# A change to a kernel

A Trainium2 kernel in raw Bass. Each change is traced through the code before it is run; then its result is given, and at the end why.

## The inputs

From the reference program:

~~~python
kernel_name = 'mk_prb_d2_jaxref_r8_19a2d9'
~~~

The reference program's inputs, by name, type and shape:

~~~text
L0_attn_x: float32 [8, 512, 128]
L0_attn_w_in: float32 [384, 128]
L0_attn_b_in: float32 [384]
L0_attn_w_out: float32 [128, 128]
L0_attn_b_out: float32 [128]
L0_ffn_weight_q: int8 [128, 128]
L0_ffn_weight_scale: float32 [128]
L0_ffn_bias: float32 [128]
L1_attn_Wk: float32 [128, 128]
L1_attn_bk: float32 [128]
L1_attn_Wq: float32 [128, 128]
L1_attn_bq: float32 [128]
L1_attn_Wv: float32 [128, 128]
L1_attn_bv: float32 [128]
L1_ffn_norm_scale: float32 [128]
L1_ffn_w_router: float32 [8, 128]
L1_ffn_w_up: float32 [8, 512, 128]
L1_ffn_w_down: float32 [8, 128, 256]
~~~

## The kernel

This version passes the check below. Parts that the changes do not touch are left out, as marked.

~~~python
from contextlib import ExitStack
import concourse.bass as bass
from concourse import mybir
F32 = mybir.dt.float32
BF16 = mybir.dt.bfloat16
I32 = mybir.dt.int32
U32 = mybir.dt.uint32
ALU = mybir.AluOpType
ACT = mybir.ActivationFunctionType
AX = mybir.AxisListType
P = 128
NB = 8
T = 512
NT = T // P
H = 16
HD = P // H
HG = 4
# ... lines 18 to 36 left out
def ahead(u, first):
    if first and u < UNITS // 2:
        return [(1 + u // 2, v) for v in ((4, 5), (6, 7), (0, 1), (2, 3))[u]]
# ... lines 40 to 46 stand in the diff
        return ctx.enter_context(nc.sbuf_tensor(name, shape, dt))
    def sem(name):
        return ctx.enter_context(nc.semaphore(name))
# ... lines 50 to 52 left out
    wq = sb("wq", [P, P], BF16)
    b_col = sb("b_col", [P, 2])
    bq_col = sb("bq_col", [P, 1])
    bv_row = sb("bv_row", [P, P])
    ws_row = sb("ws_row", [P, P])
# ... lines 58 to 64 stand in the diff
    mhalf = sb("mhalf", [P, NT])
    xb = sb("xb", [P, NT, P])
    stats = sb("stats", [P, NT, 6])
# ... lines 68 to 83 left out
    xnT = [sb(f"xnT{i}", [P, T]) for i in range(2)]
# ... lines 85 to 97 left out
    ctxT = sb("ctxT", [P, T])
    x1s = sb("x1s", [P, NT, P])
    A = [ctx.enter_context(nc.psum_tensor(f"A{i}", [P, 512], F32)) for i in range(2)]
    SB = [ctx.enter_context(nc.psum_tensor(f"SB{i}", [P, 2, 512], F32)) for i in range(2)]
    PV = ctx.enter_context(nc.psum_tensor("PV", [P, 512], F32))
# ... lines 103 to 115 stand in the diff
     dve_rec, dve_ctx, dve_x1,
     act_bq, act_xnT, act_xqT, act_qf, act_q1, act_q2, act_kf, act_k1, act_k2, act_exp, act_pv, act_mT, act_ctxT,
     pe_xnT, pe_q, pe_k, pe_xqT, pe_ffn, pe_v, pe_A, pe_B, pe_PV, pe_mT, pe_ctx, pe_ctxT, pe_out) = (
# ... lines 119 to 130 left out
    def _(sp):
        def wait(sem, value):
            sp.wait_ge(sem, value)
            if not isinstance(value, int):
                sp.sem_inc(sp_passed)
        xv = x.rearrange("b (i p) d -> b p i d", p=P)
        x1v = x1_dram.rearrange("b (i p) d -> b p i d", p=P)
        def load_x(g):
            sp.dma_start(xb[:], xv[g]).then_inc(dma_x, 16)
# ... lines 140 to 143 left out
        def load_q(g, pg):
            wait(dma_pq, 16 * (g + 1))
            for par in range(2):
                for n, count, part in QRUNS:
                    r0 = 64 * par + HD * n
                    src = parts_dram[g, 0, part].rearrange("(b d a) t -> b d (a t)", b=2, d=HD)[par]
                    sp.dma_start(Qs[pg][r0:r0 + count * HD, :, :].rearrange("r a t -> r (a t)"),
                                 src.unsqueeze(0).to_broadcast([count, HD, H // 2 * T])).then_inc(dma_stack, 16)
                r0 = 64 * par + MROW
                sp.dma_start(Qs[pg][r0:r0 + 2, :, :], Qs[pg][r0 + 2:r0 + 4, :, :]).then_inc(dma_stack, 16)
        def load_k(g, pg):
            wait(dma_pk, 16 * (g + 1))
            for par in range(2):
                for n, count in KRUNS:
                    r0 = 64 * par + HD * n
                    src = parts_dram[g, 1].rearrange("s (b d a) t -> b s d (a t)", b=2, d=HD)[par, 0:count]
                    heads = Ks[pg][r0:r0 + count * HD, par * H // 2:(par + 1) * H // 2, :]
                    sp.dma_start(heads.rearrange("r a t -> r (a t)"), src).then_inc(dma_stack, 16)
# ... lines 162 to 169 left out
        sp.dma_start(xb[:], xv[0]).then_inc(dma_x, 16)
        sp.dma_start(w_in[:], w_inT).then_inc(dma_w, 16)
        sp.dma_start(w_out[:], w_outT).then_inc(dma_w, 16)
        sp.dma_start(wq8[:], wqT).then_inc(dma_w, 16)
        sp.dma_start(b_col[:], b_in[0:2 * P].rearrange("(c p) -> p c", p=P),
                     allow_slow_non_contiguous=True).then_inc(dma_w, 16)
        for row, src in ((bv_row, b_in[2 * P:3 * P]), (ws_row, wscale), (bo_row, b_out), (fb_row, fbias)):
            sp.dma_start(row[:], src.partition_broadcast(P)).then_inc(dma_w, 16)
# ... lines 178 to 195 left out
        def body(b, p, first, last):
# ... lines 197 to 211 left out
            if not first:
                wait(dve_x1, b)
                sp.dma_start(x1v[b - 1], x1s[:]).then_inc(dma_x1, 16)
            place_max(STEPS * b + 3, 3, p)
            if not last:
                store_parts(b + 2, 0)
                place_max(STEPS * b + 4, 0, o)
                store_parts(b + 2, 1)
# ... lines 220 to 225 stand in the diff
        sp.dma_start(x1v[NB - 1], x1s[:]).then_inc(dma_x1, 16)
# ... lines 227 to 232 stand in the diff
            pool.wait_ge(sem, value)
            if not isinstance(value, int):
                pool.sem_inc(pool_passed)
        pool.memset(ident[:], 0.0).then_inc(pool_const, 1)
        pool.memset(ident16[:], 0.0).then_inc(pool_const, 1)
        pool.memset(mask_lo[:], 0.0).then_inc(pool_const, 1)
        pool.memset(mask_hi[:], 0.0).then_inc(pool_const, 1)
        pool.memset(mhalf[:], -0.5).then_inc(pool_const, 1)
        wait(pool_const, 5)
        for m in (ident, ident16):
            pool.affine_select(out=m[:], in_=m[:], compare_op=ALU.not_equal, fill=1.0, base=0,
                               pattern=[[-1, P]], channel_multiplier=1).then_inc(pool_const, 1)
        pool.affine_select(out=mask_lo[:], in_=mask_lo[:], compare_op=ALU.is_ge, fill=NEG, base=0,
                           pattern=[[1, P]], channel_multiplier=-1).then_inc(pool_const, 1)
        pool.affine_select(out=mask_hi[:], in_=mask_hi[:], compare_op=ALU.is_ge, fill=NEG, base=0,
                           pattern=[[-1, P]], channel_multiplier=1).then_inc(pool_const, 1)
# ... lines 249 to 253 left out
        def rstd_of(g):
            wait(dve_ag, NT * (g + 1))
            pool.tensor_scalar(veps[:], mv[:, :, 1], 1e-5, None, ALU.add).then_inc(pool_ve, 1)
            wait(pool_ve, g + 1)
            pool.tensor_tensor(rstd[:], veps[:], mhalf[:], ALU.pow).then_inc(pool_rs, 1)
        def base_x(g):
# ... lines 260 to 262 left out
            pool.tensor_tensor(base0[:], xb[:], xn[:], ALU.add).then_inc(pool_b0, 1)
# ... lines 264 to 280 left out
        def base_ffn(g):
# ... lines 282 to 285 left out
            pool.tensor_tensor(base2[:], base1[:], ffn[:], ALU.add).then_inc(pool_b2, 1)
# ... lines 287 to 292 left out
        def third(g, which):
            tile, r, done, second, last = ((qp, rq, pool_q3, act_q2, dma_pq), (kp, rk, pool_k3, act_k2, dma_pk))[which]
            wait(second, g + 1)
            if not (isinstance(g, int) and g == 0):
                wait(last, 16 * g)
            pool.tensor_tensor(tile[:, 2, :], r[:], tile[:, 1, :], ALU.subtract).then_inc(done, 1)
        def masks(b, hg, kt):
            wait(act_exp, SLOTS * b + UNITS * hg + 2 * kt + 2)
            if kt > 0:
                blk = Pb[:, kt, :, 0:P]
                pool.affine_select(out=blk, in_=blk, compare_op=ALU.is_ge, fill=0.0, base=0,
                                   pattern=[[0, HG], [1, P]], channel_multiplier=-1).then_inc(pool_mask, 1)
            if kt < NT - 1:
                w = window(kt)[1]
                blk = Pb[:, kt, :, w - P:w]
                pool.affine_select(out=blk, in_=blk, compare_op=ALU.is_ge, fill=0.0, base=0,
                                   pattern=[[0, HG], [-1, P]], channel_multiplier=1).then_inc(pool_mask, 1)
# ... lines 310 to 320 left out
        wait(dve_const, 2)
# ... lines 322 to 335 left out
        def body(b, p, first, last):
            g = b + 2
            for u in range(SLOTS):
# ... lines 339 to 358 left out
                    if u == 30:
                        base_ffn(g)
# ... lines 361 to 366 stand in the diff
        SC = float(HD) ** -0.5
        act.activation(bq_col[:], b_col[:, 0:1], ACT.Copy, scale=SC).then_inc(act_bq, 1)
        def evac_xnT(g, pg):
            act.wait_ge(pe_xnT, g + 1)
            act.activation(xnT[pg][:], misc[:], ACT.Copy).then_inc(act_xnT, 1)
# ... lines 372 to 399 left out
        def exp(b, u):
# ... lines 401 to 453 left out
    def _(dve):
        def bn(g, tiles):
            dve.wait_ge(dma_x, 16 * (g + 1))
            for i in tiles:
                nc.vector.bn_stats(stats[:, i, :], xb[:, i, :]).then_inc(dve_bn, 1)
# ... lines 459 to 464 left out
        def norm(g, tiles):
# ... lines 466 to 470 left out
            for i in tiles:
                nc.vector.tensor_scalar(xn[:, i, :], xb[:, i, :], mv[:, i, 0:1], rstd[:, i:i + 1],
                                        ALU.subtract, ALU.mult).then_inc(dve_xn, 1)
# ... lines 474 to 476 left out
        def scales(g):
# ... lines 478 to 480 left out
            nc.vector.tensor_scalar(xscale[:], amax[:], 1e-6, 1.0 / 127.0, ALU.max, ALU.mult).then_inc(dve_xs, 1)
            dve.wait_ge(dve_xs, g + 1)
            nc.vector.reciprocal(xrec[:], xscale[:]).then_inc(dve_xr, 1)
        def ffn_out(g, tiles):
# ... lines 485 to 488 left out
            for i in tiles:
                nc.vector.scalar_tensor_tensor(ffn[:, i, :], misc[:, i * P:(i + 1) * P], xscale[:, i:i + 1],
                                               ws_row[:], ALU.mult, ALU.mult).then_inc(dve_ffn, 1)
        def evac_v(g, pg):
            dve.wait_ge(pe_v, g + 1)
            if isinstance(g, int) and g == 0:
                dve.wait_ge(dve_const, 6)
            elif not (isinstance(g, int) and g == 1):
                dve.wait_ge(pe_PV, STEPS * NT * (g - 1))
            nc.vector.tensor_tensor(Va[pg][:, :, :, 0:HD], misc[:].rearrange("p (i h d) -> p i h d", i=NT, d=HD),
                                    bv_row[:].rearrange("p (h d) -> p h d", d=HD).unsqueeze(1)
                                    .to_broadcast([P, NT, H, HD]), ALU.add).then_inc(dve_v, 1)
# ... lines 501 to 506 left out
        def max_parts(step, par):
# ... lines 508 to 510 left out
            src = mneg[:, par, :].rearrange("p (q a b) -> p q b a", a=2, b=2)
            dst = mp[:, par, :, :].rearrange("p q (b s a) -> p q b s a", b=2, s=2)
            nc.vector.tensor_copy(dst[:, :, :, 0, :], src).then_inc(dve_mp, 1)
            dve.wait_ge(dve_mp, 2 * step + 1)
            nc.vector.tensor_tensor(dst[:, :, :, 1, :], src, dst[:, :, :, 0, :], ALU.subtract).then_inc(dve_mp, 1)
# ... lines 516 to 599 left out
    def _(pe):
# ... lines 601 to 694 left out
        pe.wait_ge(pool_const, 9)
        pe.wait_ge(dma_w, 16 * NCONST)
        pe.wait_ge(dve_const, 1)
# ... lines 698 to 701 left out
        pe.wait_ge(dve_const, 1)
# ... lines 703 to 772 left out
NE = 8
HID = 256
TOPK = 2
TOKENS = NB * T
# ... lines 777 to 797 stand in the diff
    dest_i = sb("dest_i", [P, NT * TOPK], I32)
    dest = sb("dest", [P, NT * TOPK])
    part_i = sb("part_i", [P, 1], I32)
    part_f = sb("part_f", [P, 1])
    tile_i = sb("tile_i", [1, NTILES], I32)
    tile_f = sb("tile_f", [1, NTILES])
    nine_i = sb("nine_i", [1, NE + 1], I32)
# ... lines 805 to 811 stand in the diff
    rstd = sb("l1_rstd", [P, NT])
    xn = [sb(f"l1_xn{i}", [P, NT, P]) for i in range(2)]
# ... lines 814 to 816 left out
    rr = [sb(f"l1_rr{i}", [P, NT]) for i in range(2)]
    base = [sb(f"l1_base{i}", [P, NT, P]) for i in range(2)]
    xnT = sb("l1_xnT", [P, T])
    qT = [sb(f"l1_qT{i}", [P, T]) for i in range(2)]
    kT = [sb(f"l1_kT{i}", [P, T]) for i in range(2)]
# ... lines 822 to 833 left out
    em = sb("em", [P, NT])
# ... lines 835 to 837 left out
    M = [sb(f"M{i}", [P, NT, NE], BF16) for i in range(2)]
    S = [sb(f"S{i}", [P, NE], BF16) for i in range(2)]
# ... lines 840 to 845 left out
    cnt = sb("cnt", [P, NE])
    padp = sb("padp", [P, NE])
    padi = sb("padi", [P, NE], U32)
# ... lines 849 to 856 left out
    oh9 = sb("oh9", [1, NTILES, NE + 1])
    pv9 = sb("pv9", [1, NTILES, NE + 1])
    bt = sb("bt", [1, NTILES])
    bt2 = sb("bt2", [1, NTILES])
    Sb = [ctx.enter_context(nc.psum_tensor(f"l1_S{i}", [P, 512], F32)) for i in range(NT)]
    XV = ctx.enter_context(nc.psum_tensor("l1_XV", [P, 512], F32))
    QK = ctx.enter_context(nc.psum_tensor("l1_QK", [P, 512], F32))
# ... lines 864 to 874 stand in the diff
    dve_const, dve_bn, dve_ag, dve_xn, dve_max, dve_v, dve_rec, dve_vs, dve_out, dve_payx, dve_ra, dve_rb, dve_fin = (
        s[n] for n in "cdve bn ag xn max v rec vs out payx ra rb fin".split())
# ... lines 877 to 884 stand in the diff
    def batches(eng, body):
        body(0, 0, False, 0)
# ... lines 887 to 890 left out
    block = ctx.enter_context(nc.Block())
    @block.sync
    def _(sp):
        def wait(sem, value):
            sp.wait_ge(sem, value)
# ... lines 896 to 918 stand in the diff
        wait(dma_ex, 32)
    @block.gpsimd
    def _(pool):
        def wait(sem, value):
# ... lines 923 to 942 stand in the diff
            wait(pool_ve, g + 1)
            pool.tensor_tensor(rstd[:], veps[:], mhalf[:], ALU.pow).then_inc(pool_rs, 1)
        def rms_of(g, pg):
            wait(act_sq, NT * (g + 1))
            pool.tensor_scalar(meps[:], ssq[:], 1.0 / P, 1e-6, ALU.mult, ALU.add).then_inc(pool_me, 1)
            wait(pool_me, g + 1)
            pool.tensor_tensor(rr[pg][:], meps[:], mhalf[:], ALU.pow).then_inc(pool_rr, 1)
        def base_of(g, pg):
# ... lines 951 to 953 left out
            pool.tensor_tensor(base[pg][:], xb[pg][:], xn[pg][:], ALU.add).then_inc(pool_base, 1)
        def scatter(g, p):
            wait(dve_rb, RB * (g + 1))
            wait(act_pay2, g + 1)
            for i in range(NT):
                for k in range(TOPK):
                    pool.indirect_dma_start(
# ... lines 961 to 966 stand in the diff
        def body(g, p, last, prior):
            if not last:
# ... lines 969 to 986 stand in the diff
            for i in range(NT):
                act.wait_ge(dve_xn, NT * g + i + 1)
                act.activation(junk[:, i, :], xn[pg][:, i, :], ACT.Square, accum_out=ssq[:, i:i + 1]).then_inc(act_sq, 1)
        def evac_xnT(g):
            act.wait_ge(pe_xnT, g + 1)
            act.activation(xnT[:], XV[:], ACT.Copy).then_inc(act_xnT, 1)
        def evac_q(g, pg):
            act.wait_ge(pe_q, g + 1)
            act.activation(qT[pg][:], QK[:], ACT.Identity, bias=bqs[:, 0:1], scale=ISC).then_inc(act_q, 1)
        def evac_k(g, pg):
            act.wait_ge(pe_k, g + 1)
            act.activation(kT[pg][:], QK[:], ACT.Identity, bias=bkc[:, 0:1]).then_inc(act_k, 1)
        def gate_exp(g):
            act.wait_ge(dve_ra, RA * (g + 1))
            act.wait_ge(dve_rb, RB * g)
            act.activation(em[:], dm[:], ACT.Exp).then_inc(act_em, 1)
# ... lines 1003 to 1012 left out
        def body(g, p, last, prior):
# ... lines 1014 to 1020 left out
            if not last:
                evac_xnT(g + 1)
                evac_q(g + 1, 1 - p)
                evac_k(g + 1, 1 - p)
                squares(g + 2, p)
                copy_rows(g + 1, 1 - p)
# ... lines 1027 to 1051 stand in the diff
                dve.wait_ge(dve_bn, NT * g + i + 1)
                if not isinstance(g, int):
                    dve.sem_inc(dve_passed)
                nc.vector.bn_aggr(mv[:, i, :], stats[:, i, :]).then_inc(dve_ag, 1)
        def norm_of(g, pg):
            dve.wait_ge(pool_rs, g + 1)
            for i in range(NT):
                nc.vector.tensor_scalar(xn[pg][:, i, :], xb[pg][:, i, :], mv[:, i, 0:1], rstd[:, i:i + 1],
                                        ALU.subtract, ALU.mult).then_inc(dve_xn, 1)
        def row_of(g, pg, before):
            dve.wait_ge(dma_rows[pg], 16 * TOPK * NT * before)
            dve.wait_ge(pool_rr, g + 1)
            dve.wait_ge(dve_xn, NT * (g + 1))
            for i in range(NT):
                nc.vector.scalar_tensor_tensor(pay[pg][:, 0, i, 0:P], xn[pg][:, i, :], rr[pg][:, i:i + 1], nsr[:],
                                               ALU.mult, ALU.mult).then_inc(dve_payx, 1)
        def evac_v(g, pg):
            dve.wait_ge(pe_v, g + 1)
            nc.vector.tensor_tensor(v[pg][:], XV[:].rearrange("p (i d) -> p i d", i=NT),
                                    bvr[:].unsqueeze(1).to_broadcast([P, NT, P]), ALU.add).then_inc(dve_v, 1)
        def route_a(g, pg):
            done = [RA * g]
            def step(ins, wait=True):
                ins.then_inc(dve_ra, 1)
                done[0] = done[0] + 1
                if wait:
                    dve.wait_ge(dve_ra, done[0])
                    if not isinstance(g, int):
                        dve.sem_inc(dve_passed)
            dve.wait_ge(pe_r, g + 1)
            dve.wait_ge(act_em, g)
            step(nc.vector.tensor_tensor(sc[:], RT[:, 0:NT * NE].rearrange("p (i e) -> p i e", e=NE),
                                         rr[pg][:].unsqueeze(2).to_broadcast([P, NT, NE]), ALU.mult))
# ... lines 1085 to 1087 left out
                step(nc.vector.max_index(ix[:, i, :], mx[:, i, :], sc[:, i, :]), i == NT - 1)
            step(nc.vector.tensor_copy(ixf[:], ix[:]))
            step(nc.vector.tensor_tensor(oh[pg][:], iota8[:].unsqueeze(1).unsqueeze(1).to_broadcast([P, NT, TOPK, NE]),
# ... lines 1091 to 1097 stand in the diff
            nc.vector.tensor_tensor(Re[:], RT[:, 64:64 + NT * NE].rearrange("p (i e) -> p i e", e=NE),
                                    ebase[:].unsqueeze(1).to_broadcast([P, NT, NE]), ALU.add).then_inc(dve_rb, 1)
        def route_b(g, p):
            done = [RB * g]
            def step(ins, wait=True):
                ins.then_inc(dve_rb, 1)
                done[0] = done[0] + 1
                if wait:
                    dve.wait_ge(dve_rb, done[0])
            done[0] = done[0] + 1
            dve.wait_ge(dve_rb, done[0])
# ... lines 1109 to 1113 left out
            step(nc.vector.tensor_tensor(S[1 - p][:], S[p][:], msum[:], ALU.add), False)
            step(nc.vector.tensor_scalar(dest[:], dest[:], float(TOPK * T), None, ALU.add))
            dve.wait_ge(act_em, g + 1)
            step(nc.vector.tensor_scalar(den[:], em[:], 1.0, None, ALU.add))
            step(nc.vector.tensor_copy(
                pay[p][:, :, :, P + 1].bitcast(I32).rearrange("p k i -> p i k"),
# ... lines 1120 to 1131 stand in the diff
                dve.wait_ge(pe_S, NT * g + kt + 1)
                dve.wait_ge(act_exp, NT * g)
# ... lines 1134 to 1140 stand in the diff
                dve.wait_ge(pe_out, g)
                nc.vector.reciprocal(srec[:, kt:kt + 1], ssum[:, kt:kt + 1]).then_inc(dve_rec, 1)
                dve.wait_ge(dve_rec, NT * g + kt + 1)
                dve.wait_ge(dve_v, g + 1)
                nc.vector.tensor_scalar(vs[:, kt, :], v[p][:, kt, :], srec[:, kt:kt + 1], ISC, ALU.mult, ALU.mult)\
                    .then_inc(dve_vs, 1)
            route_b(g, p)
            if not last:
                evac_v(g + 1, o)
                norm_of(g + 2, p)
                route_a(g + 1, o)
            dve.wait_ge(pe_out, g + 1)
            dve.wait_ge(pool_base, g + 1)
            nc.vector.tensor_tensor(x2b[:, bass.ds(g * NT, NT), :], OU[:].rearrange("p (i d) -> p i d", i=NT),
                                    base[p][:], ALU.add).then_inc(dve_out, 1)
# ... lines 1156 to 1171 stand in the diff
        step(nc.vector.tensor_reduce(cum[:], cprod[:], AX.X, ALU.add))
        step(nc.vector.tensor_tensor(cx[:], cum[:], nt_f[0:1, :], ALU.subtract))
        step(nc.vector.scalar_tensor_tensor(vals[:, 0:NE], cx[:], -float(P), ebase[0:1, :], ALU.mult, ALU.add), False)
        step(nc.vector.memset(vals[:, NE:NE + 1], float(NE * CAP)))
        step(nc.vector.tensor_tensor(le[:], cum[:].unsqueeze(1).to_broadcast([1, NTILES, NE]),
                                     tile_f[:].unsqueeze(2).to_broadcast([1, NTILES, NE]), ALU.is_le))
        step(nc.vector.tensor_reduce(et[:], le[:], AX.X, ALU.add))
        step(nc.vector.tensor_tensor(oh9[:], nine_f[:].unsqueeze(1).to_broadcast([1, NTILES, NE + 1]),
                                     et[:].unsqueeze(2).to_broadcast([1, NTILES, NE + 1]), ALU.is_equal))
        step(nc.vector.tensor_tensor(pv9[:], oh9[:], vals[:].unsqueeze(1).to_broadcast([1, NTILES, NE + 1]), ALU.mult))
        step(nc.vector.tensor_reduce(bt[:], pv9[:], AX.X, ALU.add))
        step(nc.vector.scalar_tensor_tensor(bt2[:], tile_f[:], float(P), bt[:], ALU.mult, ALU.add))
        step(nc.vector.tensor_scalar(tab[:, 0, :], bt2[:], float(NE * CAP), None, ALU.min), False)
# ... lines 1185 to 1202 stand in the diff
                for j in range(i):
# ... lines 1204 to 1209 stand in the diff
            nc.tensor.matmul(QK[:], wq[:], xnT[:], start=True, stop=True).then_inc(pe_q, 1)
        def k(g):
            pe.wait_ge(act_q, g + 1)
            nc.tensor.matmul(QK[:], wk[:], xnT[:], start=True, stop=True).then_inc(pe_k, 1)
# ... lines 1214 to 1218 left out
        def router(g):
            if not (isinstance(g, int) and g == 0):
                pe.wait_ge(dve_rb, RB * (g - 1) + 1)
            for i in range(NT):
                mm = nc.tensor.matmul(RT[:, i * NE:(i + 1) * NE], xnT[:, i * P:(i + 1) * P], wrs[:],
                                      start=True, stop=True)
            mm.then_inc(pe_r, 1)
        turn(0, 0)
# ... lines 1227 to 1232 stand in the diff
            pe.wait_ge(act_k, g + 1)
            pe.wait_ge(act_exp, NT * g)
# ... lines 1235 to 1241 stand in the diff
                values(g + 1)
                k(g + 1)
# ... lines 1244 to 1246 left out
            for i in range(NT):
                for kt in range(NT):
                    mm = nc.tensor.matmul(OU[:, i * P:(i + 1) * P], pr[:, kt, i * P:(i + 1) * P], vs[:, kt, :],
# ... lines 1250 to 1258 stand in the diff
        return ctx.enter_context(nc.semaphore(name))
    R = 8
    xt = [sb(f"xt{i}", [P, ROW]) for i in range(R)]
    xT = [sb(f"xT{i}", [P, P]) for i in range(2)]
    sg = [sb(f"sg{i}", [P, HID]) for i in range(2)]
# ... lines 1264 to 1276 stand in the diff
    def tiles(eng, body):
        body(0, 0)
        with eng.Fori(1, NTILES // R - 1) as i:
            body(i * R, i)
        body(NTILES - R, NTILES // R - 1)
# ... lines 1282 to 1287 left out
    def _(sp):
        def wait(sem, value):
            sp.wait_ge(sem, value)
            if not isinstance(value, int):
                sp.sem_inc(sp_passed)
        def load(t, r):
            row = sp.value_load(tab[0:1, 0, bass.ds(t, 1)], min_val=0, max_val=NE * CAP)
            sp.dma_start(xt[r][:], xs[bass.ds(row, P), :]).then_inc(dma_t[r], 16)
# ... lines 1296 to 1302 left out
    def _(pool):
        def wait(sem, value):
# ... lines 1305 to 1314 stand in the diff
                pool.indirect_dma_start(
                    out=yk[:, :], out_offset=bass.IndirectOffsetOnAxis(ap=xt[r][:, P + 1:P + 2].bitcast(U32), axis=0),
                    in_=y[r][:], in_offset=None, bounds_check=TOKENS * TOPK - 1, oob_is_err=False)\
                    .then_inc(dma_y[r], 16)
        tiles(pool, body)
        for r in range(R):
            wait(dma_y[r], 16 * (NTILES // R))
    @block.scalar
    def _(act):
        def evac_xT(t, r):
            act.wait_ge(pe_xT, t + 1)
            act.activation(xT[r % 2][:], XT[r % 2][:, 0:P], ACT.Copy).then_inc(act_xT, 1)
        def evac_y(t, r):
            act.wait_ge(pe_dn, t + 1)
            act.activation(y[r][:], DN[r % 2][:, 0:P], ACT.Copy).then_inc(act_y, 1)
        evac_xT(0, 0)
        def body(t0, i):
            for r in range(R):
# ... lines 1333 to 1337 left out
                act.wait_ge(pe_up, t + 1)
                if lag(t0, r, 2):
                    act.wait_ge(dve_h, t - 1)
                act.activation(sg[r % 2][:], UP[r % 2][:, HID:2 * HID], ACT.Silu).then_inc(act_silu, 1)
# ... lines 1342 to 1347 left out
    def _(dve):
        def turned(t, r):
            dve.wait_ge(pe_hT, t + 1)
            nc.vector.tensor_copy(hT[r % 2][:], HT[r % 2][:, 0:HID]).then_inc(dve_hT, 1)
        def body(t0, i):
            for r in range(R):
# ... lines 1354 to 1356 left out
                dve.wait_ge(act_silu, t + 1)
                nc.vector.scalar_tensor_tensor(h[r % 2][:], sg[r % 2][:], xt[r][:, P:P + 1], UP[r % 2][:, 0:HID],
                                               ALU.mult, ALU.mult).then_inc(dve_h, 1)
# ... lines 1360 to 1362 left out
    def _(pe):
        def turn(t, r, before):
            pe.wait_ge(dma_t[r], 16 * before)
            nc.tensor.transpose(XT[r % 2][:, 0:P], xt[r][:, 0:P], ident[:]).then_inc(pe_xT, 1)
        def expert_of(t):
            return pe.value_load(tab[0:1, 1, bass.ds(t, 1)], min_val=0, max_val=NE - 1)
        def turn_h(t, r, some):
            pe.wait_ge(dve_h, t + 1)
            if some:
                pe.wait_ge(dve_hT, t - 1)
            for j in range(2):
                mm = nc.tensor.transpose(HT[r % 2][:, j * P:(j + 1) * P], h[r % 2][:, j * P:(j + 1) * P], ident[:])
            mm.then_inc(pe_hT, 1)
        def down(t, r, some, e):
            pe.wait_ge(dve_hT, t + 1)
            if some:
                pe.wait_ge(act_y, t - 1)
            for j in range(2):
                mm = nc.tensor.matmul(DN[r % 2][:, 0:P], hT[r % 2][:, j * P:(j + 1) * P],
# ... lines 1382 to 1388 stand in the diff
            for r in range(R):
                t = t0 + r
                pe.wait_ge(act_xT, t + 1)
                if lag(t0, r, 2):
                    pe.wait_ge(dve_h, t - 1)
                nc.tensor.matmul(UP[r % 2][:], xT[r % 2][:],
                                 w_up[:, bass.ds(experts_of[r], 1), :].rearrange("p a d -> p (a d)"),
                                 start=True, stop=True).then_inc(pe_up, 1)
# ... lines 1397 to 1410 left out
def combine(nc, ctx, yk, x2b, out):
# ... lines 1412 to 1414 left out
    loaded = [ctx.enter_context(nc.semaphore(f"cb_load{b}")) for b in range(NB)]
    added, done, stored = (ctx.enter_context(nc.semaphore("cb_" + n)) for n in ("added", "done", "stored"))
# ... lines 1417 to 1424 left out
    def _(dve):
        for b in range(NB):
            dve.wait_ge(loaded[b], 16)
            nc.vector.tensor_tensor(ysum[:, b], yb[:, b, :, 0, :], yb[:, b, :, 1, :], ALU.add).then_inc(added, 1)
            dve.wait_ge(added, b + 1)
            nc.vector.tensor_tensor(res[:, b], ysum[:, b], x2b[:, b * NT:(b + 1) * NT, :], ALU.add).then_inc(done, 1)
# ... lines 1431 to 1436 left out
def build(nc, x, w_inT, b_in, w_outT, b_out, wqT, wscale, fbias, WqT, bq, WkT, bk, WvT, bv, nscale, wrT,
          w_up_in, w_dn_in, out):
# ... lines 1439 to 1457 stand in the diff
    import numpy as np
    qk = w[:2 * P].reshape((2, H // 2, 2, HD) + w.shape[1:])
    return np.concatenate([np.moveaxis(qk, 1, 3).reshape((2 * P,) + w.shape[1:]), w[2 * P:]])
# ... lines 1461 to 1483 left out
~~~

## The check

Each version is built for the chip and then run in the instruction-level simulator with its race detector on. The run must end, and the outputs must be finite and agree with the reference within bounds. A version can fail by a data race, a semaphore race, a deadlock, NaN or inf, wrong values, a read of memory that it has not written, or a refusal by the build. The simulator fills memory that was never written with NaN and refuses most reads of bytes that still belong to an earlier tile. The race detector takes semaphore waits and drains, with what follows from them, as order. Queue order serves between TensorE's matmuls and transposes, except in the row-tile case below; on another engine it does not order a compute instruction's write after an earlier compute instruction's read, whatever the distance. It also counts as data races, when nothing orders them, two engines on one PSUM bank and 32-partition quadrant, reads included; two matmuls from different row tiles of one tiling mode into one bank and quadrant; and two Pool instructions in which different Q7 cores both read or both write the same 16 partitions, the cores being counted from each operand's start partition. A wait on an engine's compute instruction covers its earlier compute instructions. Most reads of SBUF or PSUM bytes last written under another tensor's name are refused, padding included.

## Change 1, to the kernel above

~~~diff
--- before.py
+++ after.py
@@ -40,7 +40,7 @@
     return [(2, u % UNITS)]
 def k_slot(h):
     return h % 2 * (H // 2) + h // 2
-def layer0(nc, ctx, x, w_inT, b_in, w_outT, b_out, wqT, wscale, fbias, x1_dram):
+def layer0(nc, ctx, x, w_inT, b_in, w_outT, b_out, wqT, wscale, fbias, x1_dram, buf, later):
     parts_dram = nc.dram_tensor("parts_dram", [NB + 1, 2, 3, P, T], BF16).ap()
     base_dram = nc.dram_tensor("base_dram", [NB + 1, P, NT, P], F32).ap()
     def sb(name, shape, dt=F32):
@@ -58,7 +58,7 @@
     bo_row = sb("bo_row", [P, P])
     fb_row = sb("fb_row", [P, P])
     bsum_row = sb("bsum_row", [P, P])
-    ident = sb("ident", [P, P])
+    ident = buf["ident"]
     ident16 = sb("ident16", [P, P], BF16)
     mask_lo = sb("mask_lo", [P, P], BF16)
     mask_hi = sb("mask_hi", [P, P], BF16)
@@ -103,13 +103,13 @@
     misc = ctx.enter_context(nc.psum_tensor("misc", [P, 512], F32))
     misc16 = misc[:, 0:256].bitcast(BF16)
     sp_passed, pool_passed, dve_passed = sem("sp_passed"), sem("pool_passed"), sem("dve_passed")
-    names = """dma_w dma_x dma_base_r dma_base_w dma_pq dma_pk dma_stack dma_m dma_x1
+    names = """dma_w dma_x dma_base_r dma_base_w dma_pq dma_pk dma_stack dma_m dma_x1 dma_later pool_later
     pool_const pool_fill dve_fill pool_rs pool_ve pool_t1 pool_t2 pool_xq pool_b0 pool_b1 pool_b2 pool_rq pool_q3 pool_rk pool_k3
     pool_mask dve_const dve_bn dve_ag dve_xn dve_amax dve_xs dve_xr dve_ffn dve_max dve_mp dve_v dve_rec dve_ctx dve_x1
     act_bq act_xnT act_xqT act_qf act_q1 act_q2 act_kf act_k1 act_k2 act_exp act_pv act_mT act_ctxT
     pe_xnT pe_q pe_k pe_xqT pe_ffn pe_v pe_A pe_B pe_PV pe_mT pe_ctx pe_ctxT pe_out""".split()
     s = {n: sem(n) for n in names}
-    (dma_w, dma_x, dma_base_r, dma_base_w, dma_pq, dma_pk, dma_stack, dma_m, dma_x1,
+    (dma_w, dma_x, dma_base_r, dma_base_w, dma_pq, dma_pk, dma_stack, dma_m, dma_x1, dma_later, pool_later,
      pool_const, pool_fill, dve_fill, pool_rs, pool_ve, pool_t1, pool_t2, pool_xq, pool_b0, pool_b1, pool_b2,
      pool_rq, pool_q3, pool_rk, pool_k3,
      pool_mask, dve_const, dve_bn, dve_ag, dve_xn, dve_amax, dve_xs, dve_xr, dve_ffn, dve_max, dve_mp, dve_v,
@@ -220,6 +220,11 @@
                 wait(pool_b2, b + 3)
                 sp.dma_start(base_dram[b + 2], base2[:]).then_inc(dma_base_w, 16)
         batches(sp, body)
+        wait(dma_x1, 16 * 2)
+        for i in range(2):
+            sp.dma_start(buf["xb"][i][:], x1v[i]).then_inc(dma_later, 16)
+        for dst, src in later:
+            sp.dma_start(dst[:], src).then_inc(dma_later, 16)
         wait(dve_x1, NB - 1)
         sp.dma_start(base_r[:], base_dram[NB - 1]).then_inc(dma_base_r, 16)
         wait(dve_x1, NB)
@@ -227,6 +232,7 @@
         wait(dma_x1, 16 * NB)
         wait(dma_base_w, 16 * (NB + 1))
         wait(dma_stack, 16 * NLOAD * NB)
+        wait(dma_later, 16 * (2 + len(later)))
     @block.gpsimd
     def _(pool):
         def wait(sem, value):
@@ -361,6 +367,11 @@
                 if u % 2 == 1:
                     masks(b, u // UNITS, (u % UNITS) // 2)
         batches(pool, body)
+        for dst, value in ((buf["tri"], 1.0), (buf["ones"], 1.0), (buf["mhalf"], -0.5)):
+            pool.memset(dst[:], value).then_inc(pool_later, 1)
+        wait(pool_later, 3)
+        pool.affine_select(out=buf["tri"][:], in_=buf["tri"][:], compare_op=ALU.is_gt, fill=0.0, base=0,
+                           pattern=[[1, P]], channel_multiplier=-1).then_inc(pool_later, 1)
     @block.scalar
     def _(act):
         act.wait_ge(dma_w, 16 * NCONST)
@@ -777,21 +788,28 @@
 ROW = P + 2
 CAP = TOKENS + P
 NTILES = -(-(TOKENS * TOPK + NE * (P - 1)) // P // 8) * 8
-def layer1(nc, ctx, x1, WqT, bq, WkT, bk, WvT, bv, nscale, wrT, xs, x2b, tab, w_up, w_dn, w_up_in, w_dn_in):
+def layer1_inputs(nc, ctx):
+    def sb(name, shape, dt=F32):
+        return ctx.enter_context(nc.sbuf_tensor("l1_" + name, shape, dt))
+    buf = {n: sb(n, [P, P]) for n in ("wq", "wk", "wv", "bvr", "nsr")}
+    buf.update({n: sb(n, [P, 1]) for n in ("bqc", "bkc", "nsc")})
+    buf["wr"] = sb("wr", [P, NE])
+    buf["ident"] = sb("ident", [P, P])
+    buf["tri"] = sb("tri", [P, P], BF16)
+    buf["ones"] = sb("ones", [P, P], BF16)
+    buf["mhalf"] = sb("mhalf", [P, NT])
+    buf["xb"] = [sb(f"xb{i}", [P, NT, P]) for i in range(2)]
+    return buf
+def layer1(nc, ctx, x1, buf, xs, x2b, tab, w_up, w_dn, w_up_in, w_dn_in):
     def sb(name, shape, dt=F32):
         return ctx.enter_context(nc.sbuf_tensor(name, shape, dt))
     def sem(name):
         return ctx.enter_context(nc.semaphore(name))
-    wq, wk, wv = (sb(n, [P, P]) for n in ("l1_wq", "l1_wk", "l1_wv"))
-    bqc, bqs, bkc, nsc = (sb(n, [P, 1]) for n in ("l1_bq", "l1_bqs", "l1_bk", "l1_ns"))
-    bvr = sb("l1_bv", [P, P])
-    nsr = sb("l1_nsr", [P, P])
-    wr = sb("l1_wr", [P, NE])
+    wq, wk, wv, bvr, nsr, bqc, bkc, nsc, wr = (
+        buf[n] for n in ("wq", "wk", "wv", "bvr", "nsr", "bqc", "bkc", "nsc", "wr"))
+    ident, tri, ones, mhalf, xb = (buf[n] for n in ("ident", "tri", "ones", "mhalf", "xb"))
+    bqs = sb("l1_bqs", [P, 1])
     wrs = sb("l1_wrs", [P, NE])
-    ident = sb("l1_ident", [P, P])
-    tri = sb("l1_tri", [P, P], BF16)
-    ones = sb("l1_ones", [P, P], BF16)
-    mhalf = sb("l1_mhalf", [P, NT])
     iota8i = sb("iota8i", [P, NE], I32)
     iota8 = sb("iota8", [P, NE])
     ebase = sb("ebase", [P, NE])
@@ -805,7 +823,6 @@
     nine_f = sb("nine_f", [1, NE + 1])
     upto = sb("upto", [1, NE, NE])
     padrow = sb("padrow", [P, ROW])
-    xb = [sb(f"l1_xb{i}", [P, NT, P]) for i in range(2)]
     stats = sb("l1_stats", [P, NT, 6])
     mv = sb("l1_mv", [P, NT, 2])
     veps = sb("l1_veps", [P, NT])
@@ -864,11 +881,11 @@
     RT = ctx.enter_context(nc.psum_tensor("l1_RT", [P, 512], F32))
     OU = ctx.enter_context(nc.psum_tensor("l1_OU", [P, 512], F32))
     sp_passed, pool_passed, dve_passed = (sem("l1s_passed_" + n) for n in ("sp", "pool", "dve"))
-    names = """w x pad_hw const cdve ve rs rms_e rr base pay2 sq xnT qT kT exp em bqs
+    names = """x pad_hw const cdve ve rs rms_e rr base pay2 sq xnT qT kT exp em bqs
         bn ag xn max v rec vs out payx ra rb fin
         p_xnT p_q p_k p_v p_r p_rank p_S p_out p_cnt sc_dma pad_dma""".split()
     s = {n: sem("l1s_" + n) for n in names}
-    dma_w, dma_x, dma_pad_hw, dma_ex = s["w"], s["x"], s["pad_hw"], sem("l1s_ex")
+    dma_x, dma_pad_hw, dma_ex = s["x"], s["pad_hw"], sem("l1s_ex")
     pool_const, pool_ve, pool_rs, pool_me, pool_rr, pool_base = (s[n] for n in "const ve rs rms_e rr base".split())
     act_pay2, act_sq, act_xnT, act_q, act_k, act_exp, act_em, act_bqs = (
         s[n] for n in "pay2 sq xnT qT kT exp em bqs".split())
@@ -877,8 +894,7 @@
     pe_xnT, pe_q, pe_k, pe_v, pe_r, pe_rank, pe_S, pe_out, pe_cnt = (
         s[n] for n in "p_xnT p_q p_k p_v p_r p_rank p_S p_out p_cnt".split())
     dma_rows, dma_pads = [sem(f"l1s_rows{i}") for i in range(2)], s["pad_dma"]
-    NW = 11
-    NCP = 11
+    NCP = 5
     RA = 13
     RB = 11
     ISC = float(P) ** -0.5
@@ -896,23 +912,15 @@
             if not isinstance(value, int):
                 sp.sem_inc(sp_passed)
         xv = x1.rearrange("b (i p) d -> b p i d", p=P)
-        sp.dma_start(xb[0][:], xv[0]).then_inc(dma_x, 16)
-        for dst, src in ((wq, WqT), (wk, WkT), (wv, WvT), (wr, wrT)):
-            sp.dma_start(dst[:], src).then_inc(dma_w, 16)
-        for dst, src in ((bqc, bq), (bkc, bk), (nsc, nscale)):
-            sp.dma_start(dst[:], src.rearrange("(p a) -> p a", a=1)).then_inc(dma_w, 16)
-        for dst, src in ((bvr, bv), (nsr, nscale)):
-            sp.dma_start(dst[:], src.partition_broadcast(P)).then_inc(dma_w, 16)
-        wait(dma_x, 16)
-        sp.dma_start(xb[1][:], xv[1]).then_inc(dma_x, 16)
         sp.dma_start(w_up[:], w_up_in).then_inc(dma_ex, 16)
         sp.dma_start(w_dn[:], w_dn_in).then_inc(dma_ex, 16)
-        wait(dve_const, 4)
+        wait(dve_const, 2)
         sp.dma_start(xs[NE * CAP:NE * CAP + P, :], padrow[:]).then_inc(dma_pad_hw, 16)
         def body(g, p, last, prior):
             if not last:
                 wait(pool_base, g + 1)
-                wait(dma_x, 16 * (g + 2))
+                if not (isinstance(g, int) and g == 0):
+                    wait(dma_x, 16 * g)
                 sp.dma_start(xb[p][:], xv[(g + 2) % NB]).then_inc(dma_x, 16)
         batches(sp, body)
         wait(dma_pad_hw, 16)
@@ -923,20 +931,6 @@
             pool.wait_ge(sem, value)
             if not isinstance(value, int):
                 pool.sem_inc(pool_passed)
-        pool.memset(ident[:], 0.0).then_inc(pool_const, 1)
-        pool.memset(tri[:], 1.0).then_inc(pool_const, 1)
-        pool.memset(ones[:], 1.0).then_inc(pool_const, 1)
-        pool.memset(mhalf[:], -0.5).then_inc(pool_const, 1)
-        wait(pool_const, 4)
-        pool.affine_select(out=ident[:], in_=ident[:], compare_op=ALU.not_equal, fill=1.0, base=0,
-                           pattern=[[-1, P]], channel_multiplier=1).then_inc(pool_const, 1)
-        pool.affine_select(out=tri[:], in_=tri[:], compare_op=ALU.is_gt, fill=0.0, base=0,
-                           pattern=[[1, P]], channel_multiplier=-1).then_inc(pool_const, 1)
-        pool.iota(iota8i[:], [[1, NE]], base=0, channel_multiplier=0).then_inc(pool_const, 1)
-        pool.iota(dest_i[:], [[TOPK * P, NT], [1, TOPK]], base=0, channel_multiplier=TOPK).then_inc(pool_const, 1)
-        pool.iota(part_i[:], [[1, 1]], base=0, channel_multiplier=1).then_inc(pool_const, 1)
-        pool.iota(tile_i[:], [[1, NTILES]], base=0, channel_multiplier=0).then_inc(pool_const, 1)
-        pool.iota(nine_i[:], [[1, NE + 1]], base=0, channel_multiplier=0).then_inc(pool_const, 1)
         def rstd_of(g):
             wait(dve_ag, NT * (g + 1))
             pool.tensor_scalar(veps[:], mv[:, :, 1], 1e-5, None, ALU.add).then_inc(pool_ve, 1)
@@ -961,6 +955,11 @@
                         out=xs[:, :], out_offset=bass.IndirectOffsetOnAxis(ap=pos[p][:, i, k:k + 1], axis=0),
                         in_=pay[p][:, k, i, :], in_offset=None).then_inc(dma_rows[p], 16)
         rstd_of(0)
+        pool.iota(iota8i[:], [[1, NE]], base=0, channel_multiplier=0).then_inc(pool_const, 1)
+        pool.iota(dest_i[:], [[TOPK * P, NT], [1, TOPK]], base=0, channel_multiplier=TOPK).then_inc(pool_const, 1)
+        pool.iota(part_i[:], [[1, 1]], base=0, channel_multiplier=1).then_inc(pool_const, 1)
+        pool.iota(tile_i[:], [[1, NTILES]], base=0, channel_multiplier=0).then_inc(pool_const, 1)
+        pool.iota(nine_i[:], [[1, NE + 1]], base=0, channel_multiplier=0).then_inc(pool_const, 1)
         rms_of(0, 0)
         rstd_of(1)
         base_of(0, 0)
@@ -969,18 +968,19 @@
                 rms_of(g + 1, 1 - p)
                 rstd_of(g + 2)
                 base_of(g + 1, 1 - p)
+            else:
+                wait(dve_fin, 3)
+                for e in range(NE):
+                    pool.indirect_dma_start(
+                        out=xs[:, :], out_offset=bass.IndirectOffsetOnAxis(ap=padi[:, e:e + 1], axis=0),
+                        in_=padrow[:], in_offset=None).then_inc(dma_pads, 16)
             scatter(g, p)
         batches(pool, body)
-        wait(dve_fin, 3)
-        for e in range(NE):
-            pool.indirect_dma_start(out=xs[:, :], out_offset=bass.IndirectOffsetOnAxis(ap=padi[:, e:e + 1], axis=0),
-                                    in_=padrow[:], in_offset=None).then_inc(dma_pads, 16)
         for rows in dma_rows:
             wait(rows, 16 * TOPK * NT * NB // 2)
         wait(dma_pads, 16 * NE)
     @block.scalar
     def _(act):
-        act.wait_ge(dma_w, 16 * 9)
         act.activation(bqs[:], bqc[:], ACT.Copy, scale=ISC).then_inc(act_bqs, 1)
         def squares(g, pg):
             act.wait_ge(pool_rr, g)
@@ -1027,25 +1027,11 @@
         batches(act, body)
     @block.vector
     def _(dve):
-        dve.wait_ge(pool_const, NCP)
-        nc.vector.tensor_copy(iota8[:], iota8i[:]).then_inc(dve_const, 1)
-        nc.vector.tensor_scalar(ebase[:], iota8i[:], float(CAP), None, ALU.mult).then_inc(dve_const, 1)
-        nc.vector.memset(padrow[:], 0.0).then_inc(dve_const, 1)
-        dve.wait_ge(dve_const, 3)
-        nc.vector.memset(padrow[:, P + 1:P + 2].bitcast(I32), TOKENS * TOPK).then_inc(dve_const, 1)
-        nc.vector.tensor_scalar(dest[:], dest_i[:], -float(TOPK * T), None, ALU.add).then_inc(dve_const, 1)
-        nc.vector.tensor_copy(part_f[:], part_i[:]).then_inc(dve_const, 1)
-        nc.vector.tensor_copy(tile_f[:], tile_i[:]).then_inc(dve_const, 1)
-        nc.vector.tensor_copy(nine_f[:], nine_i[:]).then_inc(dve_const, 1)
-        nc.vector.memset(S[0][:], 0.0).then_inc(dve_const, 1)
-        nc.vector.tensor_tensor(upto[:], iota8[0:1, :].unsqueeze(1).to_broadcast([1, NE, NE]),
-                                iota8[0:1, :].unsqueeze(2).to_broadcast([1, NE, NE]), ALU.is_le).then_inc(dve_const, 1)
-        dve.wait_ge(dma_w, 16 * 9)
-        nc.vector.tensor_scalar(wrs[:], wr[:], nsc[:, 0:1], None, ALU.mult).then_inc(dve_const, 1)
-        dve.wait_ge(dve_const, 11)
         def stat(g, pg):
-            dve.wait_ge(dma_x, 16 * (g + 1))
-            dve.wait_ge(pool_ve, g)
+            if not (isinstance(g, int) and g < 2):
+                dve.wait_ge(dma_x, 16 * (g - 1))
+            if not (isinstance(g, int) and g == 0):
+                dve.wait_ge(pool_ve, g)
             for i in range(NT):
                 nc.vector.bn_stats(stats[:, i, :], xb[pg][:, i, :]).then_inc(dve_bn, 1)
             for i in range(NT):
@@ -1091,7 +1077,6 @@
                                          ixf[:, :, 0:TOPK].unsqueeze(3).to_broadcast([P, NT, TOPK, NE]), ALU.is_equal))
             step(nc.vector.tensor_tensor(M[pg][:], oh[pg][:, :, 0, :], oh[pg][:, :, 1, :], ALU.add), False)
             step(nc.vector.tensor_tensor(dm[:], mx[:, :, 1], mx[:, :, 0], ALU.subtract))
-            assert True
         def ranks(g):
             dve.wait_ge(pe_rank, g + 1)
             dve.wait_ge(dve_rb, RB * g)
@@ -1120,12 +1105,40 @@
                 dest[:].rearrange("p (i k) -> p i k", k=TOPK)))
             step(nc.vector.reciprocal(pay[p][:, 0, :, P], den[:]))
             step(nc.vector.tensor_tensor(pay[p][:, 1, :, P], em[:], pay[p][:, 0, :, P], ALU.mult), False)
-        for g in range(2):
-            stat(g, g)
-            norm_of(g, g)
+        stat(0, 0)
+        nc.vector.memset(padrow[:], 0.0).then_inc(dve_const, 1)
+        dve.wait_ge(dve_const, 1)
+        nc.vector.memset(padrow[:, P + 1:P + 2].bitcast(I32), TOKENS * TOPK).then_inc(dve_const, 1)
+        nc.vector.tensor_scalar(wrs[:], wr[:], nsc[:, 0:1], None, ALU.mult).then_inc(dve_const, 1)
+        norm_of(0, 0)
+        stat(1, 1)
+        dve.wait_ge(pool_const, NCP)
+        nc.vector.tensor_copy(iota8[:], iota8i[:]).then_inc(dve_const, 1)
+        nc.vector.tensor_scalar(ebase[:], iota8i[:], float(CAP), None, ALU.mult).then_inc(dve_const, 1)
+        nc.vector.tensor_scalar(dest[:], dest_i[:], -float(TOPK * T), None, ALU.add).then_inc(dve_const, 1)
+        nc.vector.tensor_copy(part_f[:], part_i[:]).then_inc(dve_const, 1)
+        nc.vector.tensor_copy(tile_f[:], tile_i[:]).then_inc(dve_const, 1)
+        nc.vector.tensor_copy(nine_f[:], nine_i[:]).then_inc(dve_const, 1)
+        nc.vector.memset(S[0][:], 0.0).then_inc(dve_const, 1)
+        dve.wait_ge(dve_const, 10)
+        nc.vector.tensor_tensor(upto[:], iota8[0:1, :].unsqueeze(1).to_broadcast([1, NE, NE]),
+                                iota8[0:1, :].unsqueeze(2).to_broadcast([1, NE, NE]), ALU.is_le).then_inc(dve_const, 1)
+        norm_of(1, 1)
+        dve.wait_ge(dve_const, 11)
         row_of(0, 0, 0)
         evac_v(0, 0)
         route_a(0, 0)
+        fin = [0]
+        def step(ins, wait=True):
+            ins.then_inc(dve_fin, 1)
+            fin[0] += 1
+            if wait:
+                dve.wait_ge(dve_fin, fin[0])
+        def rows_to_pad():
+            dve.wait_ge(pe_cnt, 1)
+            step(nc.vector.tensor_copy(cnt[:], RT[:, 128:128 + NE]))
+            step(nc.vector.scalar_tensor_tensor(padp[:], cnt[:], part_f[:, 0:1], ebase[:], ALU.add, ALU.add))
+            step(nc.vector.tensor_copy(padi[:], padp[:]), False)
         def body(g, p, last, prior):
             o = 1 - p
             for kt in range(NT):
@@ -1134,7 +1147,9 @@
                 nc.vector.tensor_reduce(mneg[:, kt:kt + 1], Sb[kt][:], AX.X, ALU.max, negate=True)\
                     .then_inc(dve_max, 1)
             ranks(g)
-            if not last:
+            if last:
+                rows_to_pad()
+            else:
                 stat(g + 2, p)
             for kt in range(NT):
                 dve.wait_ge(act_exp, NT * g + kt + 1)
@@ -1156,16 +1171,6 @@
             if not last:
                 row_of(g + 1, o, prior)
         batches(dve, body)
-        fin = [0]
-        def step(ins, wait=True):
-            ins.then_inc(dve_fin, 1)
-            fin[0] += 1
-            if wait:
-                dve.wait_ge(dve_fin, fin[0])
-        dve.wait_ge(pe_cnt, 1)
-        step(nc.vector.tensor_copy(cnt[:], RT[:, 128:128 + NE]))
-        step(nc.vector.scalar_tensor_tensor(padp[:], cnt[:], part_f[:, 0:1], ebase[:], ALU.add, ALU.add))
-        step(nc.vector.tensor_copy(padi[:], padp[:]), False)
         step(nc.vector.tensor_scalar(nt_a[:], cnt[:], 1.0 / P, (P - 1) / P - (P - 1) / (2 * P), ALU.mult, ALU.add))
         step(nc.vector.tensor_scalar(nt_f[:], nt_a[:], MAGIC, MAGIC, ALU.add, ALU.subtract))
         step(nc.vector.tensor_tensor(cprod[:], upto[:], nt_f[0:1, :].unsqueeze(1).to_broadcast([1, NE, NE]), ALU.mult))
@@ -1185,18 +1190,16 @@
         step(nc.vector.tensor_scalar(tab[:, 1, :], et[:], float(NE - 1), None, ALU.min))
     @block.tensor
     def _(pe):
-        pe.wait_ge(pool_const, NCP)
-        pe.wait_ge(dma_w, 16 * 9)
-        pe.wait_ge(dve_const, 11)
         def turn(g, pg):
             pe.wait_ge(dve_xn, NT * (g + 1))
             pe.wait_ge(dve_v, g)
             for i in range(NT):
                 mm = nc.tensor.transpose(XV[:, i * P:(i + 1) * P], xn[pg][:, i, :], ident[:])
             mm.then_inc(pe_xnT, 1)
-        def rank(g, p):
+        def rank(g, p, last):
             pe.wait_ge(dve_ra, RA * (g + 1))
-            pe.wait_ge(dve_rb, RB * g)
+            if not (isinstance(g, int) and g == 0):
+                pe.wait_ge(dve_rb, RB * g)
             for i in range(NT):
                 out = RT[:, 64 + i * NE:64 + (i + 1) * NE]
                 nc.tensor.matmul(out, tri[:], M[p][:, i, :], start=True, stop=False)
@@ -1204,6 +1207,11 @@
                     nc.tensor.matmul(out, ones[:], M[p][:, j, :], start=False, stop=False)
                 mm = nc.tensor.matmul(out, ones[:], S[p][:], start=False, stop=True)
             mm.then_inc(pe_rank, 1)
+            if last:
+                out = RT[:, 128:128 + NE]
+                for j in range(NT):
+                    nc.tensor.matmul(out, ones[:], M[p][:, j, :], start=j == 0, stop=False)
+                nc.tensor.matmul(out, ones[:], S[p][:], start=False, stop=True).then_inc(pe_cnt, 1)
         def q(g):
             pe.wait_ge(act_xnT, g + 1)
             pe.wait_ge(act_k, g)
@@ -1227,6 +1235,7 @@
         q(0)
         values(0)
         k(0)
+        pe.wait_ge(dve_const, 3)
         router(0)
         def body(g, p, last, prior):
             o = 1 - p
@@ -1235,7 +1244,7 @@
             for kt in range(NT):
                 nc.tensor.matmul(Sb[kt][:], kT[p][:, kt * P:(kt + 1) * P], qT[p][:], start=True, stop=True)\
                     .then_inc(pe_S, 1)
-            rank(g, p)
+            rank(g, p, last)
             if not last:
                 turn(g + 1, o)
                 q(g + 1)
@@ -1250,9 +1259,7 @@
                                           start=kt == 0, stop=kt == NT - 1)
             mm.then_inc(pe_out, 1)
         batches(pe, body)
-        pe.wait_ge(dve_rb, RB * NB)
-        nc.tensor.matmul(RT[:, 128:128 + NE], ones[:], S[0][:], start=True, stop=True).then_inc(pe_cnt, 1)
-def experts(nc, ctx, xs, yk, w_up, w_dn, tab):
+def experts(nc, ctx, xs, yk, w_up, w_dn, tab, ident):
     def sb(name, shape, dt=F32):
         return ctx.enter_context(nc.sbuf_tensor(name, shape, dt))
     def sem(name):
@@ -1264,13 +1271,12 @@
     h = [sb(f"h{i}", [P, HID]) for i in range(2)]
     hT = [sb(f"hT{i}", [P, HID]) for i in range(2)]
     y = [sb(f"y{i}", [P, P]) for i in range(R)]
-    ident = sb("ex_ident", [P, P])
     XT = [ctx.enter_context(nc.psum_tensor(f"XT{i}", [P, 512], F32)) for i in range(2)]
     UP = [ctx.enter_context(nc.psum_tensor(f"UP{i}", [P, 512], F32)) for i in range(2)]
     HT = [ctx.enter_context(nc.psum_tensor(f"HT{i}", [P, 512], F32)) for i in range(2)]
     DN = [ctx.enter_context(nc.psum_tensor(f"DN{i}", [P, 512], F32)) for i in range(2)]
-    dma_w, id_ready, act_xT, act_silu, act_y, dve_h, dve_hT, pe_xT, pe_up, pe_hT, pe_dn = (
-        sem("ex_" + n) for n in "w id xT silu yo h hT pxT pup phT pdn".split())
+    act_xT, act_silu, act_y, dve_h, dve_hT, pe_xT, pe_up, pe_hT, pe_dn = (
+        sem("ex_" + n) for n in "xT silu yo h hT pxT pup phT pdn".split())
     sp_passed, pool_passed = sem("ex_sp_passed"), sem("ex_pool_passed")
     dma_t = [sem(f"ex_t{i}") for i in range(R)]
     dma_y = [sem(f"ex_y{i}") for i in range(R)]
@@ -1305,10 +1311,6 @@
             pool.wait_ge(sem, value)
             if not isinstance(value, int):
                 pool.sem_inc(pool_passed)
-        pool.memset(ident[:], 0.0).then_inc(id_ready, 1)
-        wait(id_ready, 1)
-        pool.affine_select(out=ident[:], in_=ident[:], compare_op=ALU.not_equal, fill=1.0, base=0,
-                           pattern=[[-1, P]], channel_multiplier=1).then_inc(id_ready, 1)
         def body(t0, i):
             for r in range(R):
                 wait(act_y, t0 + r + 1)
@@ -1382,7 +1384,6 @@
                                       w_dn[:, bass.ds(e * 2 + j, 1), :].rearrange("p a d -> p (a d)"),
                                       start=j == 0, stop=j == 1)
             mm.then_inc(pe_dn, 1)
-        pe.wait_ge(id_ready, 2)
         turn(0, 0, 1)
         def body(t0, i):
             experts_of = {0: expert_of(t0)}
@@ -1439,19 +1440,24 @@
     x1 = nc.dram_tensor("x1_dram", [NB, T, P], F32).ap()
     xs = nc.dram_tensor("expert_rows", [NE * CAP + P, ROW], F32).ap()
     yk = nc.dram_tensor("results", [TOKENS * TOPK, P], F32).ap()
-    with ExitStack() as ctx:
-        layer0(nc, ctx, x, w_inT, b_in, w_outT, b_out, wqT, wscale, fbias, x1)
     with ExitStack() as outer:
         def sb(name, shape, dt=F32):
             return outer.enter_context(nc.sbuf_tensor(name, shape, dt))
+        buf = layer1_inputs(nc, outer)
+        column = {"bqc": bq, "bkc": bk, "nsc": nscale}
+        later = [(buf[n], src) for n, src in (("wq", WqT), ("wk", WkT), ("wv", WvT), ("wr", wrT))]
+        later += [(buf[n], column[n].rearrange("(p a) -> p a", a=1)) for n in column]
+        later += [(buf[n], src.partition_broadcast(P)) for n, src in (("bvr", bv), ("nsr", nscale))]
+        with ExitStack() as ctx:
+            layer0(nc, ctx, x, w_inT, b_in, w_outT, b_out, wqT, wscale, fbias, x1, buf, later)
         x2b = sb("x2b", [P, NB * NT, P])
         tab = sb("tab", [1, 2, NTILES], I32)
         w_up = sb("w_up", [P, NE, 2 * HID])
         w_dn = sb("w_dn", [P, NE * 2, P])
         with ExitStack() as ctx:
-            layer1(nc, ctx, x1, WqT, bq, WkT, bk, WvT, bv, nscale, wrT, xs, x2b, tab, w_up, w_dn, w_up_in, w_dn_in)
+            layer1(nc, ctx, x1, buf, xs, x2b, tab, w_up, w_dn, w_up_in, w_dn_in)
         with ExitStack() as ctx:
-            experts(nc, ctx, xs, yk, w_up, w_dn, tab)
+            experts(nc, ctx, xs, yk, w_up, w_dn, tab, buf["ident"])
         with ExitStack() as ctx:
             combine(nc, ctx, yk, x2b, out)
 def by_parity(w):
~~~

### Trace

1. Hunks in order.
- layer0 takes `buf`, `later`; `ident` becomes `buf["ident"]`; new semaphores `dma_later`, `pool_later`.
- layer0 SP: loads `buf["xb"][0..1]` from `x1v` and the nine `later` tensors; final wait on `dma_later`.
- layer0 Pool: memsets `tri`, `ones`, `mhalf` of `buf`; `affine_select` on `tri`.
- `layer1_inputs` allocates those buffers; layer1 drops its own, drops `dma_w`; `NCP = 5`.
- layer1 SP: first loads removed, `dve_const` wait 4 to 2, `dma_x` waits renumbered.
- layer1 Pool: constants removed, iotas moved behind `rstd_of(0)`, pad scatters moved into the last body.
- layer1 ACT: `dma_w` wait removed.
- layer1 DVE: constants interleaved with `stat`/`norm_of`; `rows_to_pad` moved into the last body.
- layer1 PE: head waits removed, `dve_const` 3 before `router(0)`, count matmuls into `RT[:, 128:136]` inside `rank`.
- experts: uses the shared `ident`; `id_ready` removed.
- build: `buf` lives in `outer`, around layer0.

2. Block hand-over. The old layer1 read `x1_dram` with no wait on a layer0 semaphore, so ordering comes from the block end; the new reads of `buf` rest on that same mechanism. DMA completion is held by `wait(dma_later, 16 * (2 + len(later)))`: 2 + 4 + 3 + 2 = 11 DMAs, 176, the full count and the only wait on that semaphore. `wait(pool_later, 3)` orders the memsets before the `affine_select`. That last select (value 4) is never waited on by name; the old layer1 similarly ended on `tab` written by DVE and read in experts. What a block end drains is not printed, and the Trainium skill does not say.

3. layer0 `wait(dma_x1, 16 * 2)`. Writers: in `body`, `wait(dve_x1, b)` then `sp.dma_start(x1v[b - 1], x1s[:]).then_inc(dma_x1, 16)`, for b = 1..7. When `batches(sp, body)` returns, seven stores are issued and the semaphore is between 0 and 112. Are `x1v[0]` and `x1v[1]` landed at 32? The Trainium skill, "DMA: Bandwidth & Descriptors", states that two DMAs in flight on one semaphore can fill each other's count. Here `x1s` is a single buffer: the DVE must await store b-1 before rewriting it, and store b waits on `dve_x1` b. That DVE wait is in left-out lines, but the passing kernel likely has it to avoid a write-after-read on `x1s`. The stores are thus serial, and 32 is met exactly by stores 0 and 1. Since SP passed `wait(dve_x1, 7)`, stores 0..5 are already known complete, so the wait is long satisfied.

4. Space in layer0. Added per partition: five [P,P] fp32 2560 B, three columns 12 B, `wr` 32 B, `tri` and `ones` 512 B, `mhalf` 16 B, `xb` 2 × 2048 B; `ident` replaces an equal tile. About 7.2 KiB more. The layer0 total cannot be formed from the printed lines.

5. layer1 `dma_x` renumbering. SP body g loads batch g+2 as load number g+1, giving 16(g+1). `stat(G)` waits `16 * (G - 1)`: G=2 needs 16 (body 0), G=5 needs 64 (body 3), G=8 needs 112 (body 6). All match. SP body g waits `16 * g` before issuing, so one load is in flight at a time. The removed `pool_ve` wait at g=0 had value 0. Overwrite of `xb[p]` remains behind `wait(pool_base, g + 1)`.

6. `dve_const` count: padrow zero 1, padrow index 2, `wrs` 3, `iota8` 4, `ebase` 5, `dest` 6, `part_f` 7, `tile_f` 8, `nine_f` 9, `S[0]` 10, `upto` 11. SP waits 2 for `padrow`, PE waits 3 for `wrs` before `router(0)`, `upto` waits 10 for `iota8`, and 11 precedes `route_a(0, 0)`. PE reads `S[0]` in `rank(0)` after `dve_ra` 13, whose instructions issue after the wait at 11. Pool reads `padrow` after `dve_fin` 3, later still.

7. Prologue cycle? DVE `stat(0)` needs nothing; Pool `rstd_of(0)` gets `dve_ag` 4; DVE `norm_of(0)` gets `pool_rs` 1; five iotas give `pool_const` 5 = `NCP`. Pool `rms_of(0)` needs `act_sq` 4, which needs `dve_xn` 4, already produced. `rstd_of(1)` needs `dve_ag` 8 from `stat(1, 1)`, issued before the `pool_const` wait. The chain runs through. `stat(1)` rewrites `mv` after `norm_of(0)` read it, and those two were already adjacent in the old loop, with the `dve_bn` waits between.

8. Count value. g=7, p=1: ones·(ΣM[1][:, j] + S[1]) against the old ones·S[0] with `S[1 - p] = S[p] + msum`. The totals agree. One group, `start=j == 0`; its first matmul clears the written bits of the bank, but the rank groups are closed and their data stays.

9. Bank `RT` in the last body. `RT` is [P, 512] fp32, one bank, all quadrants. PE: `mm.then_inc(pe_rank, 1)` on the last rank matmul, then five further matmuls into `RT[:, 128:128 + NE]`, the last raising `pe_cnt`. DVE body 7: `ranks(g)` does `dve.wait_ge(pe_rank, g + 1)` (8), `dve.wait_ge(dve_rb, RB * g)` (77), then `tensor_tensor(Re[:], RT[:, 64:64 + NT * NE]...)`. Is this read ordered against the five matmuls? `pe_rank` 8 covers only matmuls up to the one that raised it. `dve.wait_ge(pe_cnt, 1)` sits in `rows_to_pad()`, called after `ranks(g)`. PE has no wait between the `pe_rank` increment and the new matmuls, so nothing places them after the read (`dve_rb` 78) either. The DVE waits ahead in the body are `pe_S` and `act_exp` 28: earlier PE work. Columns 64..95 and 128..135 are disjoint, yet the Trainium skill, "PSUM — Partial Sum Buffer", states that two engines on the same bank and quadrant collide at disjoint columns too, and the check counts it as a race. The old code had `pe.wait_ge(dve_rb, RB * NB)` before the count matmul; that wait went with the removed block. The PE write and the DVE read of `RT` are unordered on every schedule.

10. `rows_to_pad` and the pad scatters. The steps wait `dve_fin` 1 and 2; `padi` raises 3, which Pool awaits. No cycle: `pe_cnt` needs `dve_ra` 104 and `dve_rb` 77, both from body 6. The pad rows start at `ebase + cnt + part_f`, with the final `cnt`; token rows lie below that count, and `CAP = TOKENS + P` holds the 128 pads. The now concurrent scatters address different rows of `xs`; how the detector treats indirect ranges is not shown, and Pool reaches this only after step 9's accesses, since `dve_fin` 3 follows them.

11. experts reads `ident` under the name `l1_ident`, written in layer0 and alive in `outer`; only reads follow.

12. Weighing. The certain fault is step 9: count matmuls into bank `RT` against the `ranks(7)` read, with no semaphore in either direction. Possible earlier ones are a space refusal (step 4) and an objection to the wait in step 3, neither supported by printed lines. The forecast is a PSUM bank data race in the last batch of layer1.

Verdict before the run: it fails with a data race (chance of passing: 7 in 100).

### Result

The version failed with a data race.

~~~text
PsumBankConflict: PSUM bank conflict (core 0): DVE READ(l1_RT) and the earlier PE WRITE(l1_RT) both use PSUM bank 6, partitions 0-31, and nothing orders them: the earlier instruction is PE instruction #3155 and engine DVE is only synchronized with PE instructions through #3150.
Prior Instruction I-7070 :  PE Matmult out=[dt.float32@l1_RT_set+128:[[512, 128], [1, 8]]] in=[dt.bfloat16@S1_set:[[8, 128], [1, 8]], dt.bfloat16@l1_ones_set:[[128, 128], [1, 128]]] start_tensor_calc=False stop_tensor_calc=True tile_size=(128, 128) tile_position=(0, 0)  update:S[l1s_p_cnt]++1
Current Instruction I-6725 : DVE TensorTensor wait:S[l1s_rb]>=77 out=[dt.float32@Re_set:[[32, 128], [1, 32]]] in=[dt.float32@l1_RT_set+64:[[512, 128], [1, 32]], dt.float32@ebase_set:[[8, 128], [0, 4], [1, 8]]] op=AluOpType.add  update:S[l1s_rb]++1
~~~

## Trying a fix

Step 9 found it: DVE's `Re` read of `l1_RT` at column 64, waiting only for `l1s_rb` 77, knows PE through #3150; #3155, the fifth count matmul, raises `l1s_p_cnt`. The count group needs `dve_rb` 78 first; moving `pe_cnt` before `ranks` would leave its opening unguarded.

~~~diff
--- before.py
+++ after.py
@@ -1209,4 +1209,5 @@
             mm.then_inc(pe_rank, 1)
             if last:
+                pe.wait_ge(dve_rb, RB * g + 1)
                 out = RT[:, 128:128 + NE]
                 for j in range(NT):
~~~

At g = 7 the wait asks for 78, the increment of the `Re` instruction itself, so all five matmuls follow that read; `pe_cnt` already orders the copy to `cnt`. No cycle: `ranks(7)` needs `pe_rank` 8, raised before the new wait, and `dve_rb` 77 from body 6. What remains is what the stop hid: the earlier pad scatters beside the token scatters, and the experts on the shared `ident`. Both look sound, so a pass is likely. Chance of passing: 88 in 100.

The patched version passed the check.

The run confirms that a PE wait for `dve_rb` 78 cures the fault; it was not run on a chip. The patch gives up the overlap of the five count matmuls with the `Re` read. Two remarks in the try are false. "waiting only for `l1s_rb` 77" omits `dve.wait_ge(pe_rank, g + 1)`. "would leave its opening unguarded" is wrong: `route_a(7)`'s reads already precede it through `dve_ra` 104, and a `pe_cnt` wait before the read would place all five matmuls first, so the count group need not wait for `dve_rb` 78 if that order is used.

## Why change 1 failed

The rule comes from the check and from the PSUM page that step 9 cites: two engines on one bank and quadrant need an order even at disjoint columns. Before the change, `pe.wait_ge(dve_rb, RB * NB)`, 88, put the one count matmul after the `Re` read.

A chip is exposed too: by the same page, an overlap in time raises `PSUM_COLLISION` (status 1004) and can corrupt the read. Whether the two overlap there is not run.

The trace in hindsight. Step 9 decided it. Four side remarks are off, none touching the verdict. Step 2 is wrong that the old read of `x1_dram` was ordered by the block end: SP issued that read, and SP itself had passed `wait(dma_x1, 16 * NB)` at the end of layer0. Step 2's parallel with `tab` is false: the last `tab` write goes through `step` with its wait, so DVE awaits it on `dve_fin`, while no wait names the `tri` select. Later waits cover that select all the same, since a wait on an engine's compute instruction covers its earlier compute instructions: DVE waits for `pool_rs` 1 in `norm_of(0, 0)`, and PE reads `tri` only after `dve_ra` 13. Step 4's items sum to 7228 B, about 7.1 KiB rather than 7.2. Step 10's "now concurrent" overstates the change: the earlier kernel also issued the pad scatters before its waits on `dma_rows`.

Step 2 rested on unprinted block-end behaviour, step 3 on a guessed DVE wait guarding `x1s` and on layer0's left-out `batches`, step 4 on no total, and step 8 on the left-out line that forms `msum`. The first run got past the build, which settles step 4's space doubt. The patched version keeps `wait(dma_x1, 16 * 2)`, the block hand-over, the new count sum and the moved pad scatters, so its pass settles the doubts of steps 2, 3, 8 and 10 for the simulator only.

To carry over. When matmuls are added behind a `then_inc` into a PSUM bank and 32-partition quadrant that another engine reads or writes on that semaphore, check that the new matmuls wait for that access, or that the other engine waits for the last of them, even at disjoint columns. When an instruction moves, list the waits that stood before it and find what replaces each.
